# A change to a kernel

A Trainium2 kernel in raw Bass. Each change is traced through the code before it is run; then its result is given, and at the end why.

## The inputs

From the reference program:

~~~python
kernel_name = 'mk_metaformer_d1_conv_nchw256_cc0a94'
~~~

The reference program's inputs, by name, type and shape:

~~~text
x: float32 [8, 256, 64, 64]
L0_conv_dw_w: float32 [256, 1, 3, 3]
L0_conv_dw_b: float32 [256]
L0_conv_om_w: float32 [216, 256]
L0_conv_om_b: float32 [216]
L0_conv_vp_w: float32 [256, 256]
L0_conv_vp_b: float32 [256]
L0_conv_op_w: float32 [256, 256]
L0_conv_op_b: float32 [256]
L0_ffn_gate_w: float32 [256, 8]
L0_ffn_gate_b: float32 [8]
L0_ffn_w1: float32 [8, 256, 1024]
L0_ffn_b1: float32 [8, 1024]
L0_ffn_w2: float32 [8, 1024, 256]
L0_ffn_b2: float32 [8, 256]
~~~

## The kernel

This version passes the check below. Parts that the changes do not touch are left out, as marked.

~~~python
from contextlib import ExitStack
import concourse.bass as bass
from concourse import mybir
ALU = mybir.AluOpType
ACT = mybir.ActivationFunctionType
AX = mybir.AxisListType
F32 = mybir.dt.float32
BF16 = mybir.dt.bfloat16
F32R = mybir.dt.float32r
I32 = mybir.dt.int32
U32 = mybir.dt.uint32
P = 128
TM = 512
G, PT = 8, 9
HALO = 2
BH, BW = 6, 8
RH, RW = BH + 2 * HALO, BW + 2 * HALO
Q = RH * RW
NPOS = BH * BW
TAPS = 25
TAPP = 32
PARTS = 3
def conv_features(nc, x, dw_w, dw_b, om_w, om_b, vp_w, vp_b, ident_d, mean_d,
                  v_pad, om_raw, taps_t, routed_x, room, passed):
    B, C, HW = x.shape
    W = 64
    H = HW // W
    KC = C // P
    RC = 512 // W
    N = RC * W
    NCH = HW // N
    NT = N // P
    OM = om_w.shape[1]
    TG = NT * G
    TK = 3 * PT
    WP = W + 2 * HALO
    VR = v_pad.shape[1]
    ZB = 2048
    LR = HW // C // NCH
    XM = W // (C // H)
    PE_TAPS = (0, 1)
    DVE_TAPS = tuple(t for t in range(9) if t not in PE_TAPS)
    DWN = KC * len(DVE_TAPS)
    with ExitStack() as ctx:
        def sb(name, shape, dt=F32):
            return ctx.enter_context(nc.sbuf_tensor(name, shape, dt))
        def ps(name, shape):
            return ctx.enter_context(nc.psum_tensor(name, shape, F32))
        def sem(name):
            return ctx.enter_context(nc.semaphore(name))
        ident = sb("p1_ident", [P, P])
        mean_w = sb("mean_w", [P, P])
        ones = sb("ones", [P, P])
        ones_r = sb("ones_r", [P, P], F32R)
        dw_sb = sb("dw_sb", [P, KC, 9])
        dwb_sb = sb("dwb_sb", [P, KC])
        dwb_col = sb("dwb_col", [P, KC, P])
        dw_diag = sb("dw_diag", [P, len(PE_TAPS), KC, P])
        om_sb = sb("om_sb", [P, KC, OM])
        omb_sb = sb("omb_sb", [P, OM])
        omb_sum = sb("omb_sum", [P, OM])
        omb_row = sb("omb_row", [P, 2, OM], F32R)
        vp_sb = sb("vp_sb", [P, KC, C])
        vpb_bc = sb("vpb_bc", [P, C])
        X = sb("X", [P, 2, KC, N])
        SQ = sb("SQ", [P, KC, N])
        eps = sb("eps", [P, 1])
        minus = sb("minus", [P, 1])
        OVER = sb("OVER", [P, TG, 2 * PT])
        OUT = sb("OUT", [P, 2])
        STD = sb("STD", [P, NT])
        RSTD = sb("RSTD", [P, 2, NT])
        XL = sb("XL", [P, 2, KC, H + 2, W + 2])
        F = sb("F", [P, 2, KC, N])
        OMS = sb("OMS", [P, 2, NT, OM])
        VS = sb("VS", [P, 2, NT, C])
        TENT = sb("TENT", [P, 2, 3, TG, 2 * PT])
        MTX = sb("MTX", [P, TG, 3, PT])
        RM = sb("RM", [P, 3, TG, 3, PT])
        K = sb("K", [P, 2, TG, TAPP])
        KS = sb("KS", [P, KC, N])
        KB = sb("KB", [P, 2, PARTS, KC, N], BF16)
        zero = sb("zero", [P, ZB])
        psM = ps("psM", [P, N])
        psV = psM[:, :NT]
        psVal = ps("psVal", [P, NT, C])
        psO = ps("psO", [P, N])
        psK = ps("psK", [P, KC, N])
        psF = ps("psF", [P, KC, N])
        const_in, zeroed, prep = sem("const_in"), sem("zeroed"), sem("prep")
        x_in = [sem(f"x_in{i}") for i in range(2)]
        mean_done, sub_done, sq_done, var_done = sem("mean_done"), sem("sub_done"), sem("sq_done"), sem("var_done")
        std_done, rstd_done = sem("std_done"), sem("rstd_done")
        v_mm, v_ready, turned, xl_done = sem("v_mm"), sem("v_ready"), sem("turned"), sem("xl_done")
        v_st = [sem(f"v_st{i}") for i in range(2)]
        diag_mm, dw_step, om_mm, om_out = sem("diag_mm"), sem("dw_step"), sem("om_mm"), sem("om_out")
        om_st = [sem(f"om_st{i}") for i in range(2)]
        tent_step, tent_done, mtx_done, rm_done = sem("tent_step"), sem("tent_done"), sem("mtx_done"), sem("rm_done")
        k_clr, k_first, k_add, tr_mm = sem("k_clr"), sem("k_first"), sem("k_add"), sem("tr_mm")
        ks_high, rest, ks_mid, ks_ready = sem("ks_high"), sem("rest"), sem("ks_mid"), sem("ks_ready")
        ks_st = [sem(f"ks_st{i}") for i in range(2)]
        fill_st = sem("fill_st")
        block = ctx.enter_context(nc.Block())
        LOAD, NORM, VALUE, DIAG, CONV = -2, -1, 0, NCH - 1, NCH
        OFFSETS, WEIGHTS, SUMS, SPLIT, LOWEST = NCH + 1, NCH + 2, NCH + 3, NCH + 4, NCH + 5
        CONSTS, ZEROS = 16 * 9, 8
        def stage(i, e, s, lag):
            d, c = divmod(s - lag, NCH)
            if isinstance(i, int) and not 0 <= i + d < B:
                return []
            return [(i + d, c, (i + d) * NCH + c, (e + d) % 2)]
        def stream(eng, step):
            for s in range(LOAD, NCH):
                step(0, 0, s)
            for s in range(NCH):
                step(1, 1, s)
            with eng.Fori(1, B // 2 - 1) as j:
                for e in range(2):
                    for s in range(NCH):
                        step(2 * j + e, e, s)
            for i in range(B - 2, B + 2):
                for s in range(NCH):
                    step(i, i % 2, s)
        def reach(eng, which, count):
            if not isinstance(count, int) or count > 0:
                eng.wait_ge(which, count)
        def stores(n, c, each):
            return n * (each * NCH // 2) + each * (c // 2)
        @block.sync
        def _(sp):
            sp.wait_ge(zeroed, ZEROS)
            loads = [(ident[:], ident_d), (mean_w[:], mean_d),
                     (dw_sb[:], dw_w.rearrange("(h p) t -> p h t", p=P)), (dwb_sb[:], dw_b),
                     (om_sb[:], om_w.rearrange("(h p) o -> p h o", p=P)),
                     (vp_sb[:], vp_w.rearrange("(h p) o -> p h o", p=P)),
                     (omb_sb[0:1], om_b.partition_broadcast(1)), (omb_sb[32:33], om_b.partition_broadcast(1)),
                     (vpb_bc[:], vp_b.partition_broadcast(P))]
            for dst, src in loads:
                sp.dma_start(dst, src).then_inc(const_in, 16)
            def step(i, e, s):
                for n, c, q, par in stage(i, e, s, LOWEST):
                    sp.wait_ge(ks_ready, q + 1)
                    sp.dma_start(taps_t[n, :, :, N * c:N * (c + 1)].rearrange("r p w -> p r w"),
                                 KB[:, c % 2].rearrange("p r h w -> p (r h) w")).then_inc(ks_st[c % 2], 16)
                for n, c, q, par in stage(i, e, s, VALUE):
                    sp.wait_ge(v_ready, q + 1)
                    for r in range(2):
                        y = HALO + RC * c + r
                        sp.dma_start(
                            v_pad[n, y:y + 2 * NT - 1:2, HALO:HALO + W, :].rearrange("t w c -> w t c"),
                            VS[W * r:W * (r + 1), c % 2]).then_inc(v_st[c % 2], 16)
                for n, c, q, par in stage(i, e, s, OFFSETS):
                    sp.wait_ge(om_out, 2 * q + 2)
                    sp.dma_start(om_raw[n, NT * c:NT * (c + 1)].rearrange("t p o -> p t o"), OMS[:, c % 2]) \
                        .then_inc(om_st[c % 2], 16)
                for n, c, q, par in stage(i, e, s, LOAD):
                    reach(sp, turned, q - 1)
                    sp.dma_start(X[:, c % 2], x[n, :, N * c:N * (c + 1)].rearrange("(h p) w -> p h w", p=P)) \
# ... lines 159 to 165 left out
        def _(act):
# ... lines 167 to 184 left out
            def fill(n, c):
                if c < 2:
                    at, size = ((0, top), (VR * side - below, below))[c]
                    act.dma_start(vflat[n, at:at + size].rearrange("(p z) -> p z", p=P), zero[:, :size // P]) \
                        .then_inc(fill_st, 16)
                elif c == 2:
                    sides = vflat[n, 3 * side - HALO * C:3 * side - HALO * C + (H - 1) * side].rearrange(
                        "(y z) -> y z", z=side)[:, :2 * HALO * C]
                    act.dma_start(sides, zero[:H - 1, :2 * HALO * C]).then_inc(fill_st, 16)
                elif c < 3 + fills:
                    act.dma_start(xz[n, c - 3], zero[:]).then_inc(fill_st, 16)
            def offsets(i, e, s, r):
                for n, c, q, par in stage(i, e, s, OFFSETS):
                    if r == 0:
                        reach(act, mtx_done, q - 1)
                        reach(act, om_st[c % 2], stores(n, c, 16))
                    act.wait_ge(om_mm, 2 * q + r + 1)
                    nc.scalar.activation(OMS[:, c % 2, 2 * r:2 * r + 2].rearrange("p t o -> p (t o)"), psO[:, :2 * OM],
                                         ACT.Copy).then_inc(om_out, 1)
            def step(i, e, s):
                for n, c, q, par in stage(i, e, s, VALUE):
                    act.wait_ge(var_done, q + 1)
                    reach(act, rstd_done, q)
                    nc.scalar.activation(STD[:], psV, ACT.Sqrt, bias=eps[:]).then_inc(std_done, 1)
                    fill(n, c)
                for n, c, q, par in stage(i, e, s, WEIGHTS):
# ... lines 211 to 215 left out
                    nc.scalar.activation(tent[:, 1], off, ACT.Abs).then_inc(tent_step, 1)
                    nc.scalar.activation(tent[:, 0], off, ACT.Relu, scale=-1.0)
                    nc.scalar.activation(tent[:, 2], off, ACT.Relu)
                    act.wait_ge(tent_step, q + 1)
                    nc.scalar.activation(OVER[:], tent[:, 1], ACT.Relu, bias=minus[:], accum_out=OUT[:, c % 2:c % 2 + 1])
                    nc.scalar.activation(tent[:, 1], tent[:, 1], ACT.Identity, scale=-1.0, bias=1.0) \
                        .then_inc(tent_done, 1)
                offsets(i, e, s, 0)
# ... lines 224 to 383 left out
            def value(i, e, s, t):
                for n, c, q, par in stage(i, e, s, VALUE):
                    if t == 0:
                        dve.wait_ge(v_mm, q + 1)
                        dve.wait_ge(rstd_done, q + 1)
                        reach(dve, v_st[c % 2], stores(n, c, 32))
                    ins = nc.vector.scalar_tensor_tensor(VS[:, c % 2, t], psVal[:, t], RSTD[:, c % 2, t:t + 1],
                                                         vpb_bc[:], ALU.mult, ALU.add)
                    if t == NT - 1:
                        ins.then_inc(v_ready, 1)
            def add(i, e, s, m):
                for n, c, q, par in stage(i, e, s, SUMS):
                    j, k = divmod(m + 1, 3)
                    if m == 0:
                        dve.wait_ge(k_first, q + 1)
                        dve.wait_ge(rm_done, 3 * q + 3)
                    else:
                        dve.wait_ge(k_add, q * 8 + m)
                    at = 5 * k + j
                    kk = K[:, c % 2, :, at:at + 15].rearrange("p t (v u) -> p t u v", u=5)[:, :, 0:3]
                    nc.vector.tensor_tensor(kk, kk, RM[:, j, :, k].rearrange("p t (a b) -> p t a b", a=3),
                                            ALU.add).then_inc(k_add, 1)
# ... lines 406 to 438 left out
def deform(nc, x, op_w, op_b, select_d, v_pad, taps_t, x1, passed):
    B, C, HW = x.shape
    W = 64
    H = HW // W
    KC = C // P
    NBX = W // BW
    NBY = -(-H // BH)
    CG = C // G
    GH = G // KC
    APOS = 4
    AB = NPOS // APOS
    STRIP = 3
    LAST = H - BH * (NBY - 1)
    SELW = select_d.shape[1]
    TR = PARTS * TAPP
    XS = 4
    WP, VR = v_pad.shape[2], v_pad.shape[1]
    NM = BH * W
    strips = [range(y, min(y + STRIP, NBY)) for y in range(0, NBY, STRIP)]
    NS = len(strips)
    NU = NS * KC
    NBK = STRIP * NBX
    ROWS = KC * NBY
    assert NS % 2 == 0 and AB % 2 == 0 and ROWS % 2 == 0
    with ExitStack() as ctx:
        def sb(name, shape, dt=F32):
            return ctx.enter_context(nc.sbuf_tensor(name, shape, dt))
        def ps(name, shape):
            return ctx.enter_context(nc.psum_tensor(name, shape, F32))
        def sem(name):
            return ctx.enter_context(nc.semaphore(name))
        V = sb("V", [Q, 2, NBK, C])
        KT = sb("KT", [TR, 2, GH, STRIP * BH, W], BF16)
        A = sb("A", [Q, 2, GH, NBK, NPOS])
        D = sb("D", [P, 2, KC, STRIP * BH, W])
        XR = sb("XR", [P, XS, KC, NM])
        op_sb = sb("op_sb", [P, KC, C])
        opb_sb = sb("opb_sb", [P, KC])
        SELF = sb("SELF", [TR, SELW])
        SEL = sb("SEL", [TR, SELW], BF16)
        psA = ps("psA", [P, 4, 512])
        psD = ps("psD", [P, 2, 512])
        psP = ps("psP", [P, KC, 512])
        w_in, sel_done = sem("w_in"), sem("sel_done")
        v_in = [sem(f"v_in{i}") for i in range(2)]
# ... lines 484 to 491 left out
        V_IMG = [16 * RH * sum(len(strips[s]) for s in range(k, NS, 2)) for k in range(2)]
        KT_IMG = 16 * PARTS * NU // 2
        A_IMG = NU * AB
        def height(by):
            return BH if by < NBY - 1 else LAST
        def row_at(s, h, i):
            return KC * strips[s][0] + h * len(strips[s]) + i
        def rows_through(u):
            s, h = divmod(u, KC)
            return row_at(s, h, len(strips[s]))
        def share(s, i):
            k = len(strips[s])
            return range(AB * i // k, AB * (i + 1) // k)
        def images(eng, image):
            if B > 1:
                with eng.Fori(0, B - 1) as n:
                    image(n, False)
            image(B - 1, True)
# ... lines 510 to 514 left out
            def load_values(n, s):
                for i, by in enumerate(strips[s]):
                    for r in range(RH):
                        corner = v_pad[n, BH * by + r, 0, 0:1]
                        src = bass.AP(corner.tensor, corner.offset, [[C, RW], [BW * C, NBX], [1, C]])
                        sp.dma_start(V[r:r + RH * (RW - 1) + 1:RH, s % 2, NBX * i:NBX * (i + 1)], src) \
                            .then_inc(v_in[s % 2], 16)
            load_values(0, 0)
            load_values(0, 1)
            def image(n, last):
                for s in range(NS):
                    if s + 2 < NS or not last:
                        sp.wait_ge(d_mm, n * ROWS + rows_through(KC * s + KC - 1))
                        sp.sem_inc(passed, 1)
                        load_values(n + (s + 2) // NS, (s + 2) % NS)
# ... lines 530 to 533 left out
            def columns(ap, n, by):
                return ap[n, :, NM * by:NM * by + W * height(by)].rearrange("(h p) w -> p h w", p=P)
            with pool.Fori(0, B) as n:
                def load(by):
                    k = by % XS
                    pool.wait_ge(x1_st[k], n * (16 * uses[k]) + 16 * (by // XS))
                    pool.sem_inc(passed, 1)
                    pool.dma_start(XR[:, k, :, :W * height(by)], columns(x, n, by)).then_inc(xr_in[k], 16)
# ... lines 542 to 552 left out
        def blocks_at(s, b):
            py = b * APOS // BW
            return len(strips[s]) - (strips[s][-1] == NBY - 1 and py >= LAST)
# ... lines 556 to 570 left out
        def copy_outputs(eng, who, n, s, h, i):
            r = row_at(s, h, i)
            eng.wait_ge(d_mm, n * ROWS + r + 1)
            if h == 0:
                eng.wait_ge(p_mm, n * ROWS + (KC * strips[s - 2][-1] + KC if s >= 2 else 0))
            rows = height(strips[s][i])
            dst = D[:, s % 2, h, BH * i:BH * i + rows].rearrange("q y (b x) -> q y b x", b=NBX)
            src = psD[:, r % 2, :NPOS * NBX].rearrange("q (b y x) -> q y b x", b=NBX, y=BH)[:, :rows]
            if who:
                nc.vector.tensor_copy(dst, src).then_inc(d_out[1], 1)
            else:
                nc.scalar.activation(dst, src, ACT.Copy).then_inc(d_out[0], 1)
        def following(n, u, last):
            return [] if last and u + 1 == NU else [(n + (u + 1) // NU, (u + 1) % NU)]
        def copies(eng, who, n, s, h, i, last):
            if row_at(s, h, i) % 2 == who:
                copy_outputs(eng, who, n, s, h, i)
            for m, v in following(n, KC * s + h, last):
                for b in share(s, i):
                    if b % 2 == who:
                        copy_matrices(eng, who, m, v, b)
# ... lines 592 to 594 left out
            def load_taps(n, u):
                s, h = divmod(u, KC)
                c0 = NM * strips[s][0]
                size = W * sum(height(by) for by in strips[s])
                for r in range(PARTS):
                    act.dma_start(KT[TAPP * r:TAPP * (r + 1), u % 2].rearrange("p g y w -> p g (y w)")[:, :, :size],
                                  parts[n, r, h, :, :, c0:c0 + size]).then_inc(kt_in[u % 2], 16)
# ... lines 602 to 607 left out
            def image(n, last):
                for s in range(NS):
                    for h in range(KC):
                        u = KC * s + h
                        for i in range(len(strips[s])):
                            copies(act, 0, n, s, h, i, last)
                        if u + 3 < NU or not last:
                            act.wait_ge(a_mm, n * A_IMG + AB * (u + 2))
                            act.sem_inc(passed, 1)
                            load_taps(n + (u + 3) // NU, (u + 3) % NU)
# ... lines 618 to 624 left out
            def residual(n, by):
                k, size = by % XS, W * height(by)
                dve.wait_ge(xr_in[k], n * (16 * len(range(k, NBY, XS))) + 16 * (by // XS) + 16)
                for m in range(KC):
                    dve.wait_ge(p_mm, n * ROWS + KC * by + m + 1)
                    xs = XR[:, k, m, :size]
                    nc.vector.scalar_tensor_tensor(xs, psP[:, m, :size], opb_sb[:, m:m + 1], xs, ALU.add, ALU.add) \
                        .then_inc(res_done, 1)
            def image(n, last):
                for s in range(NS):
                    for h in range(KC):
                        for i in range(len(strips[s])):
                            copies(dve, 1, n, s, h, i, last)
                            if s and h == 0:
                                residual(n, strips[s - 1][i])
                    if s and len(strips[s - 1]) > len(strips[s]):
                        residual(n, strips[s - 1][-1])
                for by in strips[-1]:
                    residual(n, by)
            images(dve, image)
        @block.tensor
        def _(pe):
# ... lines 647 to 679 left out
            def project(n, s, i):
# ... lines 681 to 685 left out
                for m in range(KC):
                    pe.wait_ge(res_done, n * ROWS + max(KC * by + m - 1, 0))
                    for h in range(KC):
                        prod = nc.tensor.matmul(
                            psP[:, m, :size], op_sb[:, h, P * m:P * (m + 1)],
                            D[:, s % 2, h, BH * i:BH * i + height(by)].rearrange("p y w -> p (y w)"),
                            start=(h == 0), stop=(h == KC - 1))
                    prod.then_inc(p_mm, 1)
            for b in range(AB):
                matrices(0, 0, b)
# ... lines 696 to 710 left out
def resample(nc, x, op_w, op_b, ident_d, pix, geo, v_pad, om_raw, sampled, x1, flag):
    B, C, HW = x.shape
    W = 64
    KC = C // P
    TI = HW // P
    WP = v_pad.shape[2]
    CG = C // G
    NK = 4 * PT
    GO = 3 * PT
    TOP = float(W + 2)
    values = v_pad.rearrange("n y w (g c) -> (n y w g) c", g=G)
    om_t = om_raw.rearrange("n t p o -> (n t) p o")
    with ExitStack() as ctx:
        def sb(name, shape, dt=F32):
            return ctx.enter_context(nc.sbuf_tensor("f_" + name, shape, dt))
        def sem(name):
            return ctx.enter_context(nc.semaphore("f_" + name))
# ... lines 728 to 730 left out
        PIX = sb("PIX", [P, 2, PT])
        OMG = sb("OMG", [P, GO])
        GEO = sb("GEO", [P, 2])
        XY = sb("XY", [P, 2, PT])
        II = sb("II", [P, 2, PT], I32)
        FL = sb("FL", [P, 2, PT])
        OV = sb("OV", [P, 2, PT])
        FR = sb("FR", [P, 2, 2, PT])
        ROW = sb("ROW", [P, PT])
        IDX = sb("IDX", [P, 4, PT], U32)
        WC = sb("WC", [P, 4, PT])
        GV = sb("GV", [P, NK, CG])
        ACC = sb("ACC", [P, CG])
        ST = sb("ST", [P, C])
        SC = sb("SC", [P, KC, P])
        XR = sb("XR", [P, KC, P])
        psT = ctx.enter_context(nc.psum_tensor("f_psT", [P, KC, P], F32))
        psP = ctx.enter_context(nc.psum_tensor("f_psP", [P, KC, P], F32))
# ... lines 749 to 751 left out
        DS = 13
# ... lines 753 to 799 left out
        def _(dve):
            V = nc.vector
# ... lines 802 to 808 left out
                        def run(ins):
                            done[0] += 1
                            ins.then_inc(step, 1)
                            dve.wait_ge(step, k * DS + done[0])
# ... lines 813 to 861 left out
        def _(act):
            fast = act.value_load(flag, min_val=0, max_val=1)
            with act.If(fast < 1):
                with act.Fori(0, B * TI) as k:
                    act.wait_ge(turned, k + 1)
                    nc.scalar.activation(SC[:], psT[:], ACT.Copy).then_inc(copied, 1)
def route(nc, x1, gate_w, gate_b, cst, xe, CAP, NJ, tables, yrow, wgt, passed):
    B, C, HW = x1.shape
    E = gate_b.shape[0]
    KC = C // P
    N = 512
    NT = N // P
    NCH = HW // N
    NK = B * NCH
    NTOK = NK * NT
    KMAX = CAP // TM
    with ExitStack() as ctx:
        def sb(name, shape, dt=F32):
            return ctx.enter_context(nc.sbuf_tensor(name, shape, dt))
        def ps(name, shape):
            return ctx.enter_context(nc.psum_tensor(name, shape, F32))
        def sem(name):
            return ctx.enter_context(nc.semaphore(name))
# ... lines 885 to 897 left out
        XC = sb("XC", [P, 2, KC, N])
        ST = sb("ST", [P, NT, 6])
        MV = sb("MV", [P, NT, 2])
        STD = sb("p3_STD", [P, NT])
        RS = sb("RS", [P, 2, NT])
        NB = sb("NB", [P, 2, NT])
        XT = sb("XT", [P, 2, NT, C])
        LT = sb("LT", [P, NT, E])
        MX = sb("MX", [P, NT])
        EQ = sb("EQ", [P, NT, E])
        FI = sb("FI", [P, NT])
        OH = sb("OH", [P, NT + 1, E], BF16)
        PO = sb("PO", [P, NT, E])
        PB = sb("PB", [P, NT, E])
        POS = sb("POS", [P, NT])
        ROW = sb("ROW", [P, NT])
        KEEP = sb("KEEP", [P, NT])
        IDX = sb("IDX", [P, 2, NT], U32)
        cnt = sb("cnt", [P, E])
        LALL = sb("LALL", [P, NTOK, E])
        OHALL = sb("OHALL", [P, NTOK, E])
        PALL = sb("PALL", [P, NTOK])
        small = sb("small", [P, 8, E])
        CMP = sb("CMP", [P, E, KMAX])
        JC = sb("JC", [P, NJ, E])
        JT = sb("JT", [P, 4, NJ])
        W1 = sb("W1", [P, NTOK])
        psT = ps("psT", [P, 2, 2, 2, C])
        psG = ps("psG", [P, 2, NT, 512 // NT])
        psC = ps("psC", [P, NT + 1, E])
        c_in, zeroed = sem("c_in"), sem("p3_zeroed")
        x_in = [sem(f"p3_x_in{i}") for i in range(2)]
# ... lines 930 to 938 left out
        NC_IN = 16 * (len(consts) + len(rows) + 1)
        DCH = 13
        def chunks(eng, front, back):
            front(0, 0)
            if B > 1:
                with eng.Fori(0, B - 1) as n:
                    for c in range(NCH):
                        front(n + (c + 1) // NCH, (c + 1) % NCH)
                        back(n, c)
            for c in range(NCH):
                if c + 1 < NCH:
                    front(B - 1, c + 1)
                back(B - 1, c)
        @block.sync
        def _(sp):
            for dst, src in consts:
                sp.dma_start(dst[:], src).then_inc(c_in, 16)
            for dst, src in rows:
                sp.dma_start(dst[:], src.partition_broadcast(P)).then_inc(c_in, 16)
            sp.dma_start(gw[:], gate_w.rearrange("(h p) e -> p h e", p=P)).then_inc(c_in, 16)
            with sp.Fori(0, B) as n:
                for c in range(NCH):
                    sp.wait_ge(g_mm, n * NCH + max(c - 1, 0))
                    sp.dma_start(XC[:, c % 2], x1[n, :, N * c:N * (c + 1)].rearrange("(h p) w -> p h w", p=P)) \
                        .then_inc(x_in[c % 2], 16)
# ... lines 964 to 985 left out
            def count(n, c):
                pe.wait_ge(oh_done, n * NCH + c + 1)
                nc.tensor.matmul(psC[:], tri[:], OH[:], start=True, stop=True)
                for t in range(NT):
                    last = nc.tensor.matmul(psC[:, t + 1:], ones_b[:],
                                            OH[:, t:t + 1].broadcast_to([P, NT - t, E]),
                                            start=False, stop=True, skip_group_check=True)
                last.then_inc(c_mm, 1)
            chunks(pe, turn, count)
        @block.scalar
        def _(act):
            act.wait_ge(zeroed, 5)
            with act.Fori(0, B) as n:
                for c in range(NCH):
                    act.wait_ge(mv_done, n * (NT * NCH) + NT * (c + 1))
                    nc.scalar.activation(STD[:], MV[:, :, 1], ACT.Sqrt, bias=eps[:]).then_inc(std_done, 1)
                    act.wait_ge(nb_done, n * NCH + c + 1)
                    act.wait_ge(sc_st[c % 2], n * (16 * NT * NCH // 2) + 16 * NT * (c // 2))
                    for t in range(NT):
                        nc.scalar.activation(XT[:, c % 2, t], psT[:, c % 2, t // 2, t % 2], ACT.Identity,
                                             bias=NB[:, c % 2, t:t + 1], scale=RS[:, c % 2, t:t + 1]) \
                            .then_inc(xt_done, 1)
            act.wait_ge(fin, 2)
# ... lines 1009 to 1028 left out
        def _(dve):
            dve.wait_ge(c_in, NC_IN)
            dve.wait_ge(zeroed, 5)
            def over(ap, k):
                return ap.unsqueeze(1).broadcast_to([P, k, E])
            def per(ap, k):
                return ap.unsqueeze(2).broadcast_to([P, k, E])
            V = nc.vector
            V.tensor_copy(tri[:], trif[:]).then_inc(gw_done, 1)
            dve.wait_ge(gw_mm, 1)
            for h in range(KC):
                V.scalar_tensor_tensor(gw[:, h], psC[:, 0], -1.0 / C, gw[:, h], ALU.mult, ALU.add).then_inc(gw_done, 1)
            def statistics(n, c):
                dve.wait_ge(t_mm, n * NCH + c + 1)
                for t in range(NT):
                    V.bn_stats(ST[:, t], psT[:, c % 2, t // 2, t % 2]).then_inc(st_done, 1)
                    yield
                dve.wait_ge(st_done, n * (NT * NCH) + NT * (c + 1))
                dve.sem_inc(passed, 1)
                for t in range(NT):
                    V.bn_aggr(MV[:, t], ST[:, t]).then_inc(mv_done, 1)
            def scales(n, c):
                dve.wait_ge(std_done, n * NCH + c + 1)
                dve.wait_ge(xt_done, n * (NT * NCH) + NT * max(c - 1, 0))
                V.reciprocal(RS[:, c % 2], STD[:]).then_inc(rs_done, 1)
                dve.wait_ge(rs_done, n * NCH + c + 1)
                V.scalar_tensor_tensor(NB[:, c % 2], MV[:, :, 0], -1.0, RS[:, c % 2], ALU.mult, ALU.mult) \
                    .then_inc(nb_done, 1)
            def places(n, c, between, beside):
                base = n * (DCH * NCH) + DCH * c
                done = [0]
                def step(ins):
                    done[0] += 1
                    ins.then_inc(pos_step, 1)
                    if done[0] < 6:
                        next(between, None)
                    dve.wait_ge(pos_step, base + done[0])
                dve.wait_ge(rs_done, n * NCH + c + 1)
                dve.wait_ge(g_mm, n * NCH + c + 1)
                tiles = bass.ds(n * (NT * NCH) + NT * c, NT)
                step(V.tensor_tensor(LT[:], psG[:, c % 2, :, :E], per(RS[:, c % 2], NT), ALU.mult))
                step(V.tensor_tensor(LT[:], LT[:], over(gb[:], NT), ALU.add))
                V.tensor_copy(LALL[:, tiles], LT[:])
                step(V.tensor_reduce(MX[:], LT[:], AX.X, ALU.max))
                step(V.tensor_tensor(EQ[:], LT[:], per(MX[:], NT), ALU.is_equal))
                step(V.tensor_tensor(EQ[:], EQ[:], over(rank[:], NT), ALU.mult))
                step(V.tensor_reduce(FI[:], EQ[:], AX.X, ALU.max))
                V.tensor_tensor(OH[:, :NT], EQ[:], per(FI[:], NT), ALU.is_equal).then_inc(oh_done, 1)
                for _ in between:
                    pass
                dve.wait_ge(oh_done, n * NCH + c + 1)
                V.tensor_copy(OHALL[:, tiles], OH[:, :NT])
                step(V.tensor_tensor(PB[:], OH[:, :NT], over(ebase[:], NT), ALU.mult))
                V.tensor_reduce(ROW[:], PB[:], AX.X, ALU.add)
                dve.wait_ge(c_mm, n * NCH + c + 1)
                step(V.tensor_tensor(PO[:], psC[:, :NT], over(cnt[:], NT), ALU.add))
                step(V.tensor_tensor(PO[:], PO[:], OH[:, :NT], ALU.mult))
                V.tensor_tensor(cnt[:], cnt[:], psC[:, NT], ALU.add)
                step(V.tensor_reduce(POS[:], PO[:], AX.X, ALU.add))
                beside()
                V.tensor_copy(PALL[:, tiles], POS[:])
                V.tensor_scalar(KEEP[:], POS[:], float(CAP), None, ALU.is_lt)
                step(V.tensor_tensor(ROW[:], ROW[:], own[:, tiles], ALU.subtract))
                step(V.tensor_tensor(ROW[:], ROW[:], POS[:], ALU.add))
                step(V.tensor_tensor(ROW[:], ROW[:], KEEP[:], ALU.mult))
                assert done[0] == DCH
                dve.wait_ge(sc_st[c % 2], n * (16 * NT * NCH // 2) + 16 * NT * (c // 2))
                V.tensor_tensor(IDX[:, c % 2], ROW[:], own[:, tiles], ALU.add).then_inc(idx_done, 1)
            def image(n, last):
                for c in range(NCH):
                    following = [] if last and c + 1 == NCH else [(n + (c + 1) // NCH, (c + 1) % NCH)]
                    between = iter(())
                    for at in following:
                        between = statistics(*at)
                    places(n, c, between, lambda: [scales(*at) for at in following])
            for _ in statistics(0, 0):
                pass
            scales(0, 0)
            if B > 1:
                with dve.Fori(0, B - 1) as n:
                    image(n, False)
            image(B - 1, True)
            dve.wait_ge(idx_done, NK)
            done = [0]
            def last(ins):
                done[0] += 1
                ins.then_inc(fin, 1)
                dve.wait_ge(fin, done[0])
            last(V.tensor_reduce(W1[:], LALL[:], AX.X, ALU.max))
            last(V.tensor_tensor(LALL[:], LALL[:], per(W1[:], NTOK), ALU.subtract))
            kept, ntile, first, end = small[:, 0], small[:, 1], small[:, 2], small[:, 3]
            last(V.tensor_scalar(kept, cnt[:], float(CAP), None, ALU.min))
            last(V.tensor_tensor(CMP[:], kept.unsqueeze(2).broadcast_to([P, E, KMAX]),
                                 steps[:].unsqueeze(1).broadcast_to([P, E, KMAX]), ALU.is_gt))
            last(V.tensor_reduce(ntile, CMP[:], AX.X, ALU.add))
            last(V.memset(first, 0.0))
            for e in range(1, E):
                last(V.tensor_tensor(first[:, e:e + 1], first[:, e - 1:e], ntile[:, e - 1:e], ALU.add))
            last(V.tensor_tensor(end, first, ntile, ALU.add))
            last(V.tensor_tensor(JC[:], jota[:].unsqueeze(2).broadcast_to([P, NJ, E]), over(end, NJ), ALU.is_ge))
            last(V.tensor_reduce(JT[:, 0], JC[:], AX.X, ALU.add))
            last(V.tensor_tensor(JC[:], JC[:], over(ntile, NJ), ALU.mult))
            last(V.tensor_reduce(JT[:, 1], JC[:], AX.X, ALU.add))
            last(V.tensor_tensor(JT[:, 1], jota[:], JT[:, 1], ALU.subtract))
            last(V.tensor_scalar(JT[:, 0], JT[:, 0], float(E - 1), None, ALU.min))
            last(V.tensor_scalar(JT[:, 1], JT[:, 1], float(KMAX - 1), float(TM), ALU.min, ALU.mult))
            last(V.scalar_tensor_tensor(JT[:, 2], JT[:, 0], float(CAP), JT[:, 1], ALU.mult, ALU.add))
            last(V.tensor_copy(tables[:, 0], JT[0:1, 0]))
            last(V.tensor_copy(tables[:, 1], JT[0:1, 2]))
            last(V.tensor_tensor(OHALL[:], OHALL[:], over(first, NTOK), ALU.mult))
            last(V.tensor_reduce(own[:], OHALL[:], AX.X, ALU.add))
            last(V.scalar_tensor_tensor(own[:], own[:], float(TM), PALL[:], ALU.mult, ALU.add))
            last(V.tensor_scalar(PALL[:], PALL[:], float(CAP), None, ALU.is_lt))
            last(V.tensor_tensor(yrow[:], own[:], PALL[:], ALU.mult))
            dve.wait_ge(fin_act, 1)
            last(V.tensor_reduce(W1[:], LALL[:], AX.X, ALU.add))
            last(V.reciprocal(W1[:], W1[:]))
            last(V.tensor_tensor(wgt[:], W1[:], PALL[:], ALU.mult))
def experts(nc, xe, w1, b1, w2, b2, ident_d, ye, CAP, NJ, tables, room, passed):
    E, C, FF = w1.shape
    KC = C // P
    FC = FF // P
    NT = TM // P
    HB = 4
    assert NJ % 2 == 1
    with ExitStack() as ctx:
        def sb(name, shape, dt=F32):
            return ctx.enter_context(nc.sbuf_tensor(name, shape, dt))
        def ps(name, shape):
            return ctx.enter_context(nc.psum_tensor(name, shape, F32))
        def sem(name):
            return ctx.enter_context(nc.semaphore(name))
        ident = sb("p4_ident", [P, P])
        W1 = sb("w1_sb", [P, 2, KC, FF])
        W2 = sb("w2_sb", [P, 2, FC, C])
        W1S = sb("w1_split", [P, 2, 2, KC, FF], F32R)
        W2S = sb("w2_split", [P, 2, 2, FC, C], F32R)
        B1 = sb("b1_sb", [P, 2, FC])
        B2 = sb("b2_sb", [P, 2, C])
        XR = sb("p4_XR", [P, 2, NT, C])
        XS = sb("x_split", [P, 2, KC, TM], F32R)
        HM = sb("HM", [P, HB, TM])
        HS = sb("h_split", [P, 2, FC, TM], F32R)
        Y = sb("Y", [P, 2, NT, C])
        ABS = sb("ABS", [P, NT, C])
        ASUM = sb("ASUM", [P, 1])
        psT = ps("p4_psT", [P, KC, TM])
        psH = ps("psH", [P, 2, TM])
        psY = ps("psY", [P, NT, 512])
        id_in, zeroed = sem("id_in"), sem("p4_zeroed")
        w_in = [sem(f"p4_w_in{i}") for i in range(2)]
        b_in = [sem(f"p4_b_in{i}") for i in range(2)]
        x_in = [sem(f"p4_x_in{i}") for i in range(2)]
        y_st = [sem(f"y_st{i}") for i in range(2)]
        t_mm, x_high, x_low, w_high, w_low, h_mm, h_out, h_high, h_low, y_mm, y_out, abs_out, sum_done = (
            sem(n) for n in ("p4_t_mm", "x_high", "x_low", "w_high", "w_low", "h_mm", "h_out", "h_high",
                             "h_low", "y_mm", "y_out", "abs_out", "sum_done"))
        block = ctx.enter_context(nc.Block())
        def tiles(eng, tile):
            with eng.Fori(0, (NJ - 1) // 2) as i:
                tile(2 * i, 0, i, False)
                tile(2 * i + 1, 1, i, False)
            tile(NJ - 1, 0, (NJ - 1) // 2, True)
        @block.sync
        def _(sp):
            sp.dma_start(ident[:], ident_d).then_inc(id_in, 16)
            def load(j, s, before):
                expert = sp.value_load(tables[0:1, 0, bass.ds(j, 1)], min_val=0, max_val=E - 1)
                row = sp.value_load(tables[0:1, 1, bass.ds(j, 1)], min_val=0, max_val=E * CAP - TM)
                if before is not None:
                    sp.wait_ge(t_mm, before)
                    sp.sem_inc(passed, 1)
                sp.dma_start(XR[:, s], xe[bass.ds(row, TM), :].rearrange("(t p) c -> p t c", p=P)) \
                    .then_inc(x_in[s], 16)
                if before is not None:
                    sp.wait_ge(w_low, 2 * before)
                    sp.sem_inc(passed, 1)
                sp.dma_start(W1[:, s], w1[bass.ds(expert, 1)].rearrange("e (h p) f -> p (e h) f", p=P)) \
                    .then_inc(w_in[s], 16)
                sp.dma_start(W2[:, s], w2[bass.ds(expert, 1)].rearrange("e (m p) c -> p (e m) c", p=P)) \
                    .then_inc(w_in[s], 16)
                if before is not None:
                    sp.wait_ge(y_out, before)
                    sp.sem_inc(passed, 1)
                sp.dma_start(B1[:, s], b1[bass.ds(expert, 1)].rearrange("e p m -> p (e m)")).then_inc(b_in[s], 16)
                sp.dma_start(B2[:, s], b2[bass.ds(expert, 1)].rearrange("e c -> (e c)").partition_broadcast(P)) \
                    .then_inc(b_in[s], 16)
            for s in range(2):
                load(s, s, None)
            with sp.Fori(0, (NJ - 3) // 2) as i:
                for s in range(2):
                    load(2 * i + s + 2, s, 2 * i + s + 1)
            load(NJ - 1, 0, NJ - 2)
        @block.gpsimd
        def _(pool):
            nc.gpsimd.memset(room[:, 0:1], 0.0).then_inc(zeroed, 1)
            nc.gpsimd.memset(Y[:, 1], 0.0).then_inc(zeroed, 1)
            pool.wait_ge(zeroed, 2)
            def add_sum(j):
                pool.wait_ge(abs_out, j + 1)
                pool.wait_ge(sum_done, j)
                nc.gpsimd.tensor_tensor(room[:, 0:1], room[:, 0:1], ASUM[:], ALU.add).then_inc(sum_done, 1)
            def tile(j, s, i, last):
                pool.wait_ge(y_out, j + 1)
                pool.dma_start(ye[bass.ds(j * TM, TM), :].rearrange("(t p) c -> p t c", p=P), Y[:, s]) \
                    .then_inc(y_st[s], 16)
                add_sum(j)
            tiles(pool, tile)
            add_sum(NJ)
            for s in range(2):
                pool.wait_ge(y_st[s], 16 * ((NJ + 1 - s) // 2))
        @block.tensor
        def _(pe):
            def product(out, a, b, start, stop):
                nc.tensor.matmul(out, a[0], b[0], start=start, stop=False)
                nc.tensor.matmul(out, a[0], b[1], start=False, stop=False)
                return nc.tensor.matmul(out, a[1], b[0], start=False, stop=stop)
            def turn(j, s, i):
                pe.wait_ge(x_in[s], i * 16 + 16)
                pe.wait_ge(x_low, j)
                for h in range(KC):
                    for t in range(NT):
                        last = nc.tensor.transpose(psT[:, h, P * t:P * (t + 1)],
                                                   XR[:, s, t, P * h:P * (h + 1)], ident[:])
                last.then_inc(t_mm, 1)
            def hidden(j, s):
                for done, count in ((x_high, j + 1), (x_low, j + 1), (w_high, 2 * j + 1), (w_low, 2 * j + 1)):
                    pe.wait_ge(done, count)
                for m in range(FC):
                    pe.wait_ge(h_out, j * FC + max(m - 1, 0))
                    for h in range(KC):
                        prod = product(psH[:, m % 2], [W1S[:, s, k, h, P * m:P * (m + 1)] for k in range(2)],
                                       [XS[:, k, h] for k in range(2)], h == 0, h == KC - 1)
                    prod.then_inc(h_mm, 1)
            def output(j, s):
                pe.wait_ge(w_high, 2 * j + 2)
                pe.wait_ge(w_low, 2 * j + 2)
                pe.wait_ge(y_out, j)
                for m in range(FC):
                    pe.wait_ge(h_high, j * FC + m + 1)
                    pe.wait_ge(h_low, j * FC + m + 1)
                    for t in range(NT):
                        prod = product(psY[:, t, :C], [HS[:, k, m, P * t:P * (t + 1)] for k in range(2)],
                                       [W2S[:, s, k, m] for k in range(2)], m == 0, m == FC - 1)
                prod.then_inc(y_mm, 1)
            pe.wait_ge(id_in, 16)
            turn(0, 0, 0)
            def tile(j, s, i, last):
                hidden(j, s)
                if not last:
                    turn(j + 1, 1 - s, i + s)
                output(j, s)
            tiles(pe, tile)
        @block.scalar
        def _(act):
            def columns(j):
                act.wait_ge(t_mm, j + 1)
                act.wait_ge(h_mm, j * FC)
                nc.scalar.activation(XS[:, 0], psT[:], ACT.Copy).then_inc(x_high, 1)
            def absolute(j, s):
                act.wait_ge(y_out, j)
                act.wait_ge(sum_done, j)
                nc.scalar.activation(ABS[:], Y[:, s], ACT.Abs, accum_out=ASUM[:]).then_inc(abs_out, 1)
            def high_hidden(j, m):
                act.wait_ge(h_out, j * FC + m + 1)
                nc.scalar.activation(HS[:, 0, m], HM[:, m % HB], ACT.Copy).then_inc(h_high, 1)
            def high_weights(j, s, i):
                act.wait_ge(w_in[s], i * 32 + 32)
                for w, parts in ((W1, W1S), (W2, W2S)):
                    nc.scalar.activation(parts[:, s, 0], w[:, s], ACT.Copy).then_inc(w_high, 1)
            act.wait_ge(zeroed, 2)
            columns(0)
            high_weights(0, 0, 0)
            def tile(j, s, i, last):
                act.wait_ge(b_in[s], i * 32 + 32)
                act.wait_ge(y_mm, j)
                for m in range(FC):
                    act.wait_ge(h_mm, j * FC + m + 1)
                    act.wait_ge(h_low, j * FC + max(m - HB + 1, 0))
                    nc.scalar.activation(HM[:, m % HB], psH[:, m % 2], ACT.Relu, bias=B1[:, s, m:m + 1]) \
                        .then_inc(h_out, 1)
                    if m == 0:
                        absolute(j, 1 - s)
                    else:
                        high_hidden(j, m - 1)
                high_hidden(j, FC - 1)
                if not last:
                    columns(j + 1)
                    high_weights(j + 1, 1 - s, i + s)
            tiles(act, tile)
            absolute(NJ, 0)
        @block.vector
        def _(dve):
            def low(part, whole, high):
                return nc.vector.tensor_tensor(part, whole, high, ALU.subtract)
            def low_columns(j):
                dve.wait_ge(x_high, j + 1)
                low(XS[:, 1], psT[:], XS[:, 0]).then_inc(x_low, 1)
            def low_weights(j, s, i):
                for k, (w, parts) in enumerate(((W1, W1S), (W2, W2S))):
                    dve.wait_ge(w_in[s], i * 32 + 32)
                    dve.wait_ge(w_high, 2 * j + k + 1)
                    low(parts[:, s, 1], w[:, s], parts[:, s, 0]).then_inc(w_low, 1)
            low_columns(0)
            low_weights(0, 0, 0)
            def tile(j, s, i, last):
                dve.wait_ge(y_mm, j)
                for m in range(FC):
                    dve.wait_ge(h_high, j * FC + m + 1)
                    low(HS[:, 1, m], HM[:, m % HB], HS[:, 0, m]).then_inc(h_low, 1)
                if not last:
                    low_columns(j + 1)
                    low_weights(j + 1, 1 - s, i + s)
                dve.wait_ge(y_mm, j + 1)
                dve.wait_ge(b_in[s], i * 32 + 32)
                dve.wait_ge(y_st[s], i * 16)
                dve.wait_ge(abs_out, j + 1)
                nc.vector.tensor_tensor(Y[:, s], psY[:, :, :C], B2[:, s].unsqueeze(1).broadcast_to([P, NT, C]), ALU.add) \
                    .then_inc(y_out, 1)
            tiles(dve, tile)
def all_partitions(nc, ident_d, values, flag, op, limit, compare, tag):
    with ExitStack() as ctx:
        ident = ctx.enter_context(nc.sbuf_tensor(f"{tag}_ident", [P, P], F32))
        red = ctx.enter_context(nc.sbuf_tensor(f"{tag}_red", [1, 2], F32))
        row = ctx.enter_context(nc.psum_tensor(f"{tag}_row", [P, P], F32))
        id_in, step = (ctx.enter_context(nc.semaphore(f"{tag}_{n}")) for n in ("in", "step"))
        block = ctx.enter_context(nc.Block())
        @block.sync
        def _(sp):
            sp.dma_start(ident[:], ident_d).then_inc(id_in, 16)
        @block.tensor
        def _(pe):
            pe.wait_ge(id_in, 16)
            nc.tensor.transpose(row[0:1], values, ident[:]).then_inc(step, 1)
        @block.vector
        def _(dve):
            dve.wait_ge(step, 1)
            nc.vector.tensor_reduce(red[:, 0:1], row[0:1], AX.X, op).then_inc(step, 1)
            dve.wait_ge(step, 2)
            nc.vector.tensor_scalar(red[:, 1:2], red[:, 0:1], limit, None, compare).then_inc(step, 1)
            dve.wait_ge(step, 3)
            nc.vector.tensor_copy(flag, red[:, 1:2]).then_inc(step, 1)
            dve.wait_ge(step, 4)
def combine(nc, x1, ye, ident_d, out, yrow, wgt, flag, passed, HUGE=3.4028234663852886e38):
    B, C, HW = x1.shape
    KC = C // P
    N = 512
    NT = N // P
    NCH = HW // N
    with ExitStack() as ctx:
        def sb(name, shape, dt=F32):
            return ctx.enter_context(nc.sbuf_tensor(name, shape, dt))
        def ps(name, shape):
            return ctx.enter_context(nc.psum_tensor(name, shape, F32))
        def sem(name):
            return ctx.enter_context(nc.semaphore(name))
        ident = sb("p5_ident", [P, P])
        YG = sb("YG", [P, 4, NT, C])
        XC = sb("p5_XC", [P, 4, KC, N])
        PART = sb("PART", [P, 2, NT, C])
        TEST = sb("TEST", [P, NT, C])
        IDX = sb("p5_IDX", [P, 4, NT], U32)
        WS = sb("WS", [P, 4, NT])
        psT = ps("p5_psT", [P, 2, KC, N])
        id_in = sem("p5_id_in")
        g_in = [sem(f"g_in{i}") for i in range(4)]
        x_in = [sem(f"p5_x_in{i}") for i in range(4)]
        o_st = [sem(f"o_st{i}") for i in range(4)]
        pick, scaled, clean, t_mm, added, fix = (sem(n) for n in ("pick", "scaled", "clean", "p5_t_mm", "added", "fix"))
        block = ctx.enter_context(nc.Block())
        assert NCH % 4 == 0
        QS = NCH // 4
        @block.sync
        def _(sp):
            sp.dma_start(ident[:], ident_d).then_inc(id_in, 16)
            with sp.Fori(0, B) as n:
                for c in range(NCH):
                    sp.wait_ge(o_st[c % 4], n * (16 * QS) + 16 * (c // 4))
                    sp.dma_start(XC[:, c % 4], x1[n, :, N * c:N * (c + 1)].rearrange("(h p) w -> p h w", p=P)) \
                        .then_inc(x_in[c % 4], 16)
        @block.gpsimd
        def _(pool):
            with pool.Fori(0, B) as n:
                for c in range(NCH):
                    pool.wait_ge(pick, n * NCH + c + 1)
                    pool.wait_ge(t_mm, n * NCH + max(c - 3, 0))
                    pool.sem_inc(passed, 1)
                    for t in range(NT):
                        pool.indirect_dma_start(
                            out=YG[:, c % 4, t], out_offset=None, in_=ye,
                            in_offset=bass.IndirectOffsetOnAxis(ap=IDX[:, c % 4, t:t + 1], axis=0)) \
                            .then_inc(g_in[c % 4], 16)
        def store(act, n, c):
            act.wait_ge(added, n * NCH + c + 1)
            act.dma_start(out[n, :, N * c:N * (c + 1)].rearrange("(h p) w -> p h w", p=P), XC[:, c % 4]) \
                .then_inc(o_st[c % 4], 16)
        @block.scalar
        def _(act):
            with act.Fori(0, B) as n:
                for c in range(NCH):
                    act.wait_ge(g_in[c % 4], n * (16 * NT * QS) + 16 * NT * (c // 4 + 1))
                    for t in range(NT):
                        last = nc.scalar.activation(YG[:, c % 4, t], YG[:, c % 4, t], ACT.Copy,
                                                    scale=WS[:, c % 4, t:t + 1])
                    last.then_inc(scaled, 1)
                    if c >= 1:
                        store(act, n, c - 1)
                store(act, n, NCH - 1)
            for s in range(4):
                act.wait_ge(o_st[s], 16 * QS * B)
        @block.tensor
        def _(pe):
            pe.wait_ge(id_in, 16)
            with pe.Fori(0, B) as n:
                for c in range(NCH):
                    pe.wait_ge(clean, n * NCH + c + 1)
                    pe.wait_ge(added, n * NCH + max(c - 1, 0))
                    for h in range(KC):
                        for t in range(NT):
                            last = nc.tensor.transpose(psT[:, c % 2, h, P * t:P * (t + 1)],
                                                       YG[:, c % 4, t, P * h:P * (h + 1)], ident[:])
                    last.then_inc(t_mm, 1)
        @block.vector
        def _(dve):
            V = nc.vector
            finite = dve.value_load(flag, min_val=0, max_val=1)
            def choose(n, c):
                dve.wait_ge(scaled, n * NCH + max(c - 3, 0))
                tiles = bass.ds(n * (NT * NCH) + NT * c, NT)
                V.tensor_copy(WS[:, c % 4], wgt[:, tiles])
                V.tensor_copy(IDX[:, c % 4], yrow[:, tiles]).then_inc(pick, 1)
# ... lines 1460 to 1470 left out
                        def step(ins):
                            done[0] += 1
                            ins.then_inc(fix, 1)
                            dve.wait_ge(fix, n * (10 * NCH) + 10 * c + done[0])
# ... lines 1475 to 1487 left out
def metaformer_layer(nc, x, dw_w, dw_b, om_w, om_b, vp_w, vp_b, op_w, op_b, gate_w, gate_b, w1, b1, w2, b2,
                     cst, out):
    B, C, HW = x.shape
    W = 64
    H = HW // W
    T = B * HW
    E = w1.shape[0]
    CAP = -(-5 * T // (4 * E))
    NJ = T // TM + E - 1
    OM = om_w.shape[1]
    rows = BH * -(-H // BH) + 2 * HALO
    assert CAP % TM == 0 and T % TM == 0
    def dram(name, shape, dt=F32):
        return nc.dram_tensor(name, shape, dt, kind="Internal").ap()
# ... lines 1502 to 1506 left out
    xe = dram("xe", (E * CAP + T, C))
    ye = dram("ye", (NJ * TM, C))
    with ExitStack() as ctx:
        def sb(name, shape, dt=F32):
            return ctx.enter_context(nc.sbuf_tensor(name, shape, dt))
        passed = ctx.enter_context(nc.semaphore("passed"))
# ... lines 1513 to 1527 left out
def constants(np, B, H, W, C, E):
    T = B * H * W
# ... lines 1530 to 1543 left out
    made = {
        "ident": np.eye(P), "mean": np.full((P, P), 1 / C), "select": select, "pix": pix,
        "geo": geo.reshape(-1, 2), "tri": np.triu(np.ones((P, P)), 1), "own": E * cap + np.arange(T // P)[None] * P + p[:, None],
        "rank": E - np.arange(E), "ebase": np.arange(E) * cap, "steps": np.arange(cap // TM) * TM,
        "jota": np.arange(T // TM + E - 1),
    }
    return {k: v.astype(np.float32) for k, v in made.items()}
def kernel(**inputs):
# ... lines 1552 to 1556 left out
    B, C, H, W = a["x"].shape
    E, _, FF = a["L0_ffn_w1"].shape
# ... lines 1559 to 1570 left out
    aps = {k: nc.dram_tensor(k, v.shape, F32, kind="ExternalInput").ap() for k, v in arrays.items()}
    out = nc.dram_tensor("out_0", (B, C, H * W), F32, kind="ExternalOutput").ap()
# ... lines 1573 to 1576 left out
~~~

## The check

Each version is built for the chip and then run in the instruction-level simulator with its race detector on. The run must end, and the outputs must be finite and agree with the reference within bounds. A version can fail by a data race, a semaphore race, a deadlock, NaN or inf, wrong values, a read of memory that it has not written, or a refusal by the build. The simulator fills memory that was never written with NaN and refuses most reads of bytes that still belong to an earlier tile. The race detector takes semaphore waits and drains, with what follows from them, as order. Queue order serves between TensorE's matmuls and transposes, except in the row-tile case below; on another engine it does not order a compute instruction's write after an earlier compute instruction's read, whatever the distance. It also counts as data races, when nothing orders them, two engines on one PSUM bank and 32-partition quadrant, reads included; two matmuls from different row tiles of one tiling mode into one bank and quadrant; and two Pool instructions in which different Q7 cores both read or both write the same 16 partitions, the cores being counted from each operand's start partition. A wait on an engine's compute instruction covers its earlier compute instructions. Most reads of SBUF or PSUM bytes last written under another tensor's name are refused, padding included.

## Change 1, to the kernel above

~~~diff
--- before.py
+++ after.py
@@ -10,7 +10,7 @@
 I32 = mybir.dt.int32
 U32 = mybir.dt.uint32
 P = 128
-TM = 512
+TM = 256
 G, PT = 8, 9
 HALO = 2
 BH, BW = 6, 8
@@ -1173,7 +1173,7 @@
         ABS = sb("ABS", [P, NT, C])
         ASUM = sb("ASUM", [P, 1])
         psT = ps("p4_psT", [P, KC, TM])
-        psH = ps("psH", [P, 2, TM])
+        psH = ps("psH", [P, 2, 512])
         psY = ps("psY", [P, NT, 512])
         id_in, zeroed = sem("id_in"), sem("p4_zeroed")
         w_in = [sem(f"p4_w_in{i}") for i in range(2)]
@@ -1257,7 +1257,7 @@
                 for m in range(FC):
                     pe.wait_ge(h_out, j * FC + max(m - 1, 0))
                     for h in range(KC):
-                        prod = product(psH[:, m % 2], [W1S[:, s, k, h, P * m:P * (m + 1)] for k in range(2)],
+                        prod = product(psH[:, m % 2, :TM], [W1S[:, s, k, h, P * m:P * (m + 1)] for k in range(2)],
                                        [XS[:, k, h] for k in range(2)], h == 0, h == KC - 1)
                     prod.then_inc(h_mm, 1)
             def output(j, s):
@@ -1305,7 +1305,7 @@
                 for m in range(FC):
                     act.wait_ge(h_mm, j * FC + m + 1)
                     act.wait_ge(h_low, j * FC + max(m - HB + 1, 0))
-                    nc.scalar.activation(HM[:, m % HB], psH[:, m % 2], ACT.Relu, bias=B1[:, s, m:m + 1]) \
+                    nc.scalar.activation(HM[:, m % HB], psH[:, m % 2, :TM], ACT.Relu, bias=B1[:, s, m:m + 1]) \
                         .then_inc(h_out, 1)
                     if m == 0:
                         absolute(j, 1 - s)
~~~

### Trace

1. The diff, in order:
   - `TM` goes from 512 to 256. It feeds `KMAX` and the `float(TM)` scalings in route, `NT = TM // P` and the tile shapes in experts, `NJ`, `ye`, and the constants `steps` and `jota`.
   - `psH` is declared `[P, 2, 512]` in place of `[P, 2, TM]`.
   - The `hidden` product writes `psH[:, m % 2, :TM]`.
   - The Relu reads `psH[:, m % 2, :TM]`.

2. Build assertions. `CAP % TM == 0` held for 512, so it holds for 256, as does `T % TM == 0`. `assert NJ % 2 == 1`: the old `T/512 + E - 1` was odd. Combine requires `NCH % 4 == 0`, so `T/512 = B*NCH` is even, hence E is even. The new `T/256` is even, so NJ is again odd. The loads cover 0 and 1, then 2 to NJ-2 in the Fori, then `load(NJ - 1, 0, NJ - 2)`, so every tile is loaded.

3. PSUM in experts, with C = 256, KC = 2. `psT` is 2*256*4 = 2048 bytes, one bank. `psH` is 4096 bytes, two banks; `psY` with NT = 2 is two banks. Five banks of eight. Without the padding, both halves of `psH` would lie in one bank, with PE writing one while ACT reads the other. With 512 columns, m = 0 uses one bank and m = 1 the next.

4. `psT` now holds h = 0 and h = 1 in one bank. Does a transpose for h = 1 spoil h = 0? Each is a single transpose into its own 128 columns, four of them filling 512. The Trainium skill's PSUM page says packing four 128×128 transposes with the start flag in one bank is fine, since nothing accumulates and clearing bits leaves data. Can PE write while a reader is in the bank? `columns` waits `t_mm, j + 1`; DVE waits `x_high, j + 1`; the next `turn` waits `x_low, j`. PE, ACT and DVE are thus in strict turn.

5. `psH` reuse. m = 0 waits `h_out` at j*FC, all earlier Relus; m = 1 the same value; m = 2 waits j*FC + 1, so m = 0 was read; m = FC-1 waits j*FC + FC-2. The Relu waits `h_mm` at j*FC + m + 1. The written columns 0 to 255 are exactly those read; columns 256 to 511 are never read.

6. `psY`: m is outer, t inner, so two groups are open at once. Does one start clear the other's bits? `psY[:, t, :C]` gives each t its own 512-column bank, so no. The operands `HS[:, k, m, P*t:P*(t+1)]` end at 256 = TM.

7. SBUF shapes in experts: `XR`, `XS`, `HM`, `HS`, `Y`, `ABS` all shrink with NT or TM and are accessed whole or by t < 2. `Y[:, 1]` is still zeroed for `absolute(0, 1)`. Slot reuse counts tiles, not rows: loading j waits `t_mm` at j-1, which covers turn j-2, the previous user of that slot; `Y[:, s]` waits `y_st[s]` and `abs_out`.

8. Routing arithmetic. `steps` is `arange(cap // TM) * TM`, so `ntile` counts 256-row tiles. `JT[:, 1]` is clamped to KMAX-1 and scaled by `float(TM)`, so the largest row is (E-1)*CAP + (KMAX-1)*TM = E*CAP - TM, the `value_load` bound. `own*TM + PALL` locates rows in `ye`. The tile total is at most T/TM + E - 1 = NJ, so the gather stays inside `ye`, whose NJ*TM rows are all stored.

9. Partly filled tiles read `xe` rows past the kept tokens. Who writes them? `fill` sends `zero` to `xz`; its definition and route's scatter are left out. The `xe` shape `(E * CAP + T, C)` does not depend on TM, and any tile stays within E*CAP. Smaller tiles touch no row outside that range.

10. Growth in route: `CMP`, `JC`, `JT`, `jota` roughly double, but stay small beside `LALL`. The allocations of `steps`, `jota` and `tables` (metaformer_layer) are left out; `NJ` and `KMAX` are printed as derived from TM. Semaphore counts in experts double at most, with per-j values that remain matched.

11. Weighing: no fault follows from the printed lines. The riskiest new access is PE's write of one `psH` half beside ACT's read of the other; `psH = ps("psH", [P, 2, 512])` closes it with separate banks. The shared `psT` bank is closed by `pe.wait_ge(x_low, j)`. The forecast is a pass, with slight doubt from the left-out allocations.

Verdict before the run: it passes the check (chance of passing: 92 in 100).

### Result

The version passed the check. It also gave the right result on a Trainium2 chip.

## Why change 1 passed

A near version failed with a data race:

~~~text
PsumBankConflict: PSUM bank conflict (core 0): Activation READ(psH) and the earlier PE WRITE(psH) both use PSUM bank 1, partitions 0-31, and nothing orders them: the earlier instruction is PE instruction #13493 and engine Activation is only synchronized with PE instructions through #13487.
Prior Instruction I-18913 :  PE Matmult out=[dt.float32@psH_set+256:[[512, 128], [1, 256]]] in=[dt.float32r@x_split_set+256:[[1024, 128], [1, 256]], dt.float32r@w1_split_set+3200:[[8192, 128], [1, 128]]] start_tensor_calc=False stop_tensor_calc=True tile_size=(128, 128) tile_position=(0, 0)  update:S[h_mm]++1
[cut]
~~~

From that version to this one:

~~~diff
--- before.py
+++ after.py
@@ -1174,5 +1174,5 @@
         ASUM = sb("ASUM", [P, 1])
         psT = ps("p4_psT", [P, KC, TM])
-        psH = ps("psH", [P, 2, TM])
+        psH = ps("psH", [P, 2, 512])
         psY = ps("psY", [P, NT, 512])
         id_in, zeroed = sem("id_in"), sem("p4_zeroed")
@@ -1258,5 +1258,5 @@
                     pe.wait_ge(h_out, j * FC + max(m - 1, 0))
                     for h in range(KC):
-                        prod = product(psH[:, m % 2], [W1S[:, s, k, h, P * m:P * (m + 1)] for k in range(2)],
+                        prod = product(psH[:, m % 2, :TM], [W1S[:, s, k, h, P * m:P * (m + 1)] for k in range(2)],
                                        [XS[:, k, h] for k in range(2)], h == 0, h == KC - 1)
                     prod.then_inc(h_mm, 1)
@@ -1306,5 +1306,5 @@
                     act.wait_ge(h_mm, j * FC + m + 1)
                     act.wait_ge(h_low, j * FC + max(m - HB + 1, 0))
-                    nc.scalar.activation(HM[:, m % HB], psH[:, m % 2], ACT.Relu, bias=B1[:, s, m:m + 1]) \
+                    nc.scalar.activation(HM[:, m % HB], psH[:, m % 2, :TM], ACT.Relu, bias=B1[:, s, m:m + 1]) \
                         .then_inc(h_out, 1)
                     if m == 0:
~~~

The riskiest place is `psH` between PE and ACT. `hidden` for m waits only `h_out` at `j * FC + max(m - 1, 0)`, so PE may fill one half while ACT's Relu reads the other.

That overlap is safe only if the halves lie in different PSUM banks. At `TM = 256`, `[P, 2, TM]` would be 2 × 256 × 4 = 2048 bytes, a single bank. `psH = ps("psH", [P, 2, 512])` puts each half in its own 2 KiB bank, and `:TM` at the product and the Relu keeps written and read columns equal.

The near version shows what this line prevents. Its message names an Activation read and a PE write of `psH`, both in bank 1. The write is at `psH_set+256`, the odd half, by PE #13493, while Activation is synchronized only through #13487. The gap of six matches the 2 × 3 matmuls of one m, so the read is likely the Relu of the preceding m.

The rule, from the stated check and the Trainium skill's PSUM page: two engines may not touch one bank and quadrant unordered, even at disjoint columns. The page reports a collision error on silicon for such pairs. The near version on a chip: not run.

The trace in hindsight. The forecast was right. Step 3 decided it: it counted two banks for `psH` and foresaw that without padding both halves share one. Step 5's wait counts are right; it does not say so, but they still let the two engines overlap.

Step 10 is false in "but stay small beside `LALL`". `LALL` holds NTOK × E values, with NTOK = T/128, while `JC` holds NJ × E, with NJ = T/256 + E - 1. `JC` is therefore more than half of `LALL`. The step's "(metaformer_layer)" fits only `tables`, which route takes as an argument; `steps` and `jota` are not among route's arguments, so their allocations belong to route's own left-out lines.

The passing build settles the space doubt, and the passing run settles for this input the left-out definitions in steps 9 and 10: `xz`, the scatter, `steps`, `jota` and `tables`. The chip result was also right.

To carry over. When a tile size shrinks, recount the bytes of each double-buffered PSUM tensor declared with it. Halves that share a 32-partition quadrant, and that one engine writes while another reads, must stay in separate 2 KiB banks, or be ordered by a wait.
